# A change to a kernel

A Trainium2 kernel in raw Bass. Each change is traced through the code before it is run; then its result is given, and at the end why.

## The inputs

From the reference program:

~~~python
kernel_name = 'mk_flamingo_gated_d2_seqx_r4_423b48'
~~~

The reference program's inputs, by name, type and shape:

~~~text
x: float32 [8, 256, 512]
ctx_2048: float32 [8, 256, 512]
mask_BxS2_bk0: bool [8, 256]
g_xattn: float32 [2]
g_ffn: float32 [2]
L0_xattn_ssm_kernel: float32 [32, 512]
L0_xattn_D: float32 [32]
L0_ffn_w1: float32 [1408, 512]
L0_ffn_w2: float32 [1408, 512]
L0_ffn_w3: float32 [512, 1408]
L1_ffn_w1: float32 [2048, 512]
L1_ffn_w2: float32 [2048, 512]
L1_ffn_w3: float32 [512, 2048]
~~~

## The kernel

This version passes the check below. Parts that the changes do not touch are left out, as marked.

~~~python
from contextlib import ExitStack
import concourse.bass as bass
from concourse import mybir
ALU = mybir.AluOpType
ACT = mybir.ActivationFunctionType
F32 = mybir.dt.float32
BF16 = mybir.dt.bfloat16
FP16 = mybir.dt.float16
U8 = mybir.dt.uint8
AX = mybir.AxisListType
P = 128
MAGIC = 1.5 * 2.0 ** 23
QMAX = 127.0
TINY = 1e-5
LN_EPS = 1e-5
NEG = -1e30
USCALE = 256.0
GSIZE = 64
def flamingo_two_layers(nc, x, ctx_in, mask, g_xattn, g_ffn, ssm, dskip, a_w1, a_w2, a_w3, b_w1, b_w2, b_w3, out):
    B, C, L = x.shape
    H = ssm.shape[0]
    E = C // H
    LB = L // P
    HALVES = C // P
    NT = B * HALVES
    FA = a_w1.shape[0]
    FB = b_w1.shape[0]
    JA, JB = FA // P, FB // P
    NPAIR = E * (E + 1) // 2
    PAIR0 = [sum(E - c for c in range(d)) for d in range(E)]
    HB = H * B
    G = 2
    GB = G * B
    STEPS = H // G
    assert L == 512 and C == 256 and E == 8 and FA % P == 0 and FB % 512 == 0
    with ExitStack() as ctx:
        def sb(name, shape, dt=F32):
            return ctx.enter_context(nc.sbuf_tensor(name, shape, dt))
        def sem(name):
            return ctx.enter_context(nc.semaphore(name))
# ... lines 41 to 46 stand in the diff
        stats = sb("stats", [P, NT, 6])
        mv = sb("mv", [P, NT, 2])
        rstd = sb("rstd", [P, NT])
        var_eps = sb("var_eps", [P, NT])
        st0 = sb("st0", [P, 2, 6])
        ag0 = sb("ag0", [P, 2, 2])
        ve0 = sb("ve0", [P, 2])
        rs0 = sb("rs0", [P, 2])
        neg_half = sb("neg_half", [P, NT])
        a_abs = sb("a_abs", [P, 3, JA])
        b_abs = sb("b_abs", [P, 3, JB])
        tot = sb("tot", [P, 8])
        a_mean = sb("a_mean", [P, 4])
        a_inv = sb("a_inv", [P, 4])
        a_fac = sb("a_fac", [P, 4])
        b_fac = sb("b_fac", [P, 4])
        d_sb = sb("d_sb", [H, 1])
        W0 = 3 * JA * L // 2
        S0 = W0
        arena = sb("phase_space", [P, S0 + 27200])
        def view(off, shape, dt=F32):
            n = 1
            for s in shape:
                n *= s
            words = n if dt == F32 else n // 2
            v = arena[:, off:off + words]
            if dt != F32:
                v = v.bitcast(dt)
            if len(shape) == 1:
                return v
            names = "abcd"[:len(shape)]
            return v.rearrange(f"p ({' '.join(names)}) -> p {' '.join(names)}", **dict(zip(names, shape)))
        a_wT = [view(0, [LB, FA], BF16), view(LB * FA // 2, [LB, FA], BF16), view(LB * FA, [JA, L], BF16)]
        qT = view(S0, [LB, HB, E])
        o = S0 + LB * HB * E
        toep = [view(o + s * G * L, [G, L]) for s in range(2)]
        o += 2 * G * L
        NKV = LB * GB * NPAIR
        kv = [view(o + s * NKV, [LB, GB, NPAIR]) for s in range(2)]
        o += 2 * NKV
        y_sb = [view(o + s * NKV, [LB, GB, NPAIR]) for s in range(2)]
        o += 2 * NKV
        prod = view(o, [LB, GB, E * E])
# ... lines 90 to 97 stand in the diff
        c_in = [view(o + s * L, [L]) for s in range(4)]
        o += 4 * L
        xh_l = [view(o + s * L, [L]) for s in range(4)]
        b_wT = [view(S0, [LB, FB], FP16), view(S0 + LB * FB // 2, [LB, FB], FP16),
                view(S0 + LB * FB, [JB, L], FP16)]
        S1 = S0 + 3 * JB * L // 2
        o = S0 + LB * HB * E
        res = [view(o + s * LB * P, [LB, P]) for s in range(2)]
        o += 2 * LB * P
        fa_h = [view(o + s * FA, [FA]) for s in range(2)]
        o += 2 * FA
        fa_t = [view(o + s * FA, [FA]) for s in range(2)]
        o += 2 * FA
        fa_hT = [view(o + s * FA // 2, [JA, P], BF16) for s in range(2)]
        o += FA
        fa_s = [view(o + s * 512, [512]) for s in range(2)]
        o += 2 * 512
        fa_xh = [view(o + s * L, [L]) for s in range(2)]
        o += 2 * L
        fa_q = [view(o + s * L, [L]) for s in range(2)]
        o += 2 * L
        fa_qT = [view(o + s * L // 2, [LB, P], BF16) for s in range(2)]
        o += L
        sm = view(o, [2, 16])
        o += 32
        assert o <= S0 + 27200, o - S0
        o = S1
        at_xh = [view(o + s * L, [L]) for s in range(2)]
        o += 2 * L
        at_xT = [view(o + s * LB * C, [LB, C]) for s in range(2)]
        o += 2 * LB * C
        at_mem = [view(o + s * HALVES * L, [HALVES, L]) for s in range(2)]
        o += 2 * HALVES * L
        at_v = [view(o + s * C, [C]) for s in range(4)]
        o += 4 * C
        at_p = [view(o + s * C, [C]) for s in range(4)]
        o += 4 * C
        at_pT = [view(o + s * C, [HALVES, P]) for s in range(2)]
        o += 2 * C
        mask_u8 = view(o, [B * C // 2], BF16).bitcast(U8)
        o += B * C // 4
        asm = view(o, [2, 16])
        o += 32
        valid = view(o, [B])
        o += B
# ... lines 143 to 148 stand in the diff
        NGX, NGH = L // GSIZE, FB // GSIZE
        o = S1
        fb_h = [view(o + s * FB, [FB]) for s in range(2)]
        o += 2 * FB
        fb_t = [view(o + s * FB, [FB]) for s in range(2)]
        o += 2 * FB
        fb_hT = [[view(o + (2 * s + part) * FB // 2, [JB, P], FP16) for part in range(2)] for s in range(2)]
        o += 2 * FB
        fb_sm = view(o, [2, 16])
        o += 32
        fb_gx = [view(o + s * 4 * NGX, [4, NGX]) for s in range(2)]
        o += 8 * NGX
        fb_gh = [view(o + s * 4 * NGH, [4, NGH]) for s in range(2)]
        o += 8 * NGH
        assert o <= S0 + 27200
        o = 0
        fb_s = [view(o + s * 512, [512]) for s in range(2)]
        o += 2 * 512
        fb_xh = [view(o + s * L, [L]) for s in range(2)]
        o += 2 * L
        fb_q = [view(o + s * L, [L]) for s in range(2)]
        o += 2 * L
        fb_qT = [[view(o + (2 * s + part) * L // 2, [LB, P], FP16) for part in range(2)] for s in range(2)]
        o += 2 * L
        assert o <= W0
        psum = ctx.enter_context(nc.psum_tensor("psum", [P, 8, 512], F32))
        def bank(i):
# ... lines 176 to 181 stand in the diff
        x_t = x.rearrange("b (u p) l -> (b u) p l", p=P)
        c_t = ctx_in.rearrange("b (u p) l -> (b u) p l", p=P)
        out_t = out.rearrange("b (u p) l -> (b u) p l", p=P)
        a_unit = [w.rearrange("(j p) (k c) -> j p k c", p=P, c=P) for w in (a_w1, a_w2)] \
            + [a_w3.rearrange("(k p) (j c) -> j p k c", p=P, c=P)]
        b_unit = [w.rearrange("(j p) (k c) -> j p k c", p=P, c=P) for w in (b_w1, b_w2)] \
            + [b_w3.rearrange("(k p) (j c) -> j p k c", p=P, c=P)]
        def a_dest(w, j):
            return a_wT[w][:, j, :].rearrange("p (k c) -> p k c", c=P) if w == 2 else a_wT[w][:, :, bass.ts(j, P)]
        def b_dest(w, j):
            return b_wT[w][:, j, :].rearrange("p (k c) -> p k c", c=P) if w == 2 else b_wT[w][:, :, bass.ts(j, P)]
        def rounds(eng, count, body):
            body(0, True)
            with eng.Fori(1, count) as i:
                body(i, False)
        def tiles(eng, body, count=NT):
            for k in range(2):
                body(k, k, True)
            with eng.Fori(1, count // 2) as i:
                for k in range(2):
                    body(i * 2 + k, k, False)
        def pipeline(eng, step, start=-1, ahead=2):
            for n in range(start, 4):
                step(n, n % 2, n)
            with eng.Fori(2, (NT - ahead) // 2) as i:
                for k in range(2):
# ... lines 208 to 233 left out
        s_const = sem("constants_set")
# ... lines 235 to 239 left out
        s_rstd = sem("rstd_done")
        s_ctp = sem("context_transposed")
        s_ctcp = sem("context_copied")
        s_xh = sem("xh_ready")
        s_xtp = sem("x_transposed")
        s_xtcp = [sem(f"x_copied{i}") for i in range(2)]
        with nc.Block() as block:
            @block.sync
            def _(sp):
                for i in range(4):
                    sp.dma_start(x_sb[:, 4 * i:4 * i + 4, :],
                                 x_t[4 * i:4 * i + 4].rearrange("n p l -> p n l")).then_inc(s_x[i], 16)
                def load(i, first):
                    for k in range(4):
                        if not first:
                            sp.wait_ge(s_ctp, i * 4 + (k - 3))
                        sp.dma_start(c_in[k], c_t[i * 4 + k]).then_inc(s_c[k], 16)
                rounds(sp, NT // 4, load)
            @block.gpsimd
            def _(pool):
                nc.gpsimd.memset(kpad_sb[:, L:L + P], 0.0).then_inc(s_kz, 1)
                nc.gpsimd.memset(ident[:, :], 0.0).then_inc(s_id, 1)
                nc.gpsimd.memset(ones[:, :], 1.0).then_inc(s_const, 1)
                nc.gpsimd.memset(magic[:, 0:1], MAGIC).then_inc(s_const, 1)
                nc.gpsimd.memset(magic[:, 1:2], -MAGIC).then_inc(s_const, 1)
                nc.gpsimd.memset(neg_half[:, :], -0.5).then_inc(s_const, 1)
# ... lines 266 to 271 stand in the diff
            @block.tensor
            def _(pe):
                pe.wait_ge(s_const, 5)
                def context(i, first):
                    for k in range(4):
                        pe.wait_ge(s_c[k], i * 16 + 16)
                        if not (first and k < 2):
                            pe.wait_ge(s_ctcp, i * 4 + (k - 1))
                        for lb in range(LB):
                            last = nc.tensor.transpose(bank4(k % 2)[:, lb, :], c_in[k][:, lb * P:lb * P + P],
                                                       ident[:, :])
                        last.then_inc(s_ctp, 1)
                def normed(i, first):
                    for k in range(4):
                        pe.wait_ge(s_xh, i * 4 + (k + 1))
                        if not first:
                            pe.wait_ge(s_xtcp[k % 2], i * 2 + (k // 2 - 1))
                        for lb in range(LB):
                            last = nc.tensor.transpose(bank4(2 + k)[:, lb, :], xh_l[k][:, lb * P:lb * P + P],
                                                       ident[:, :])
                        last.then_inc(s_xtp, 1)
                rounds(pe, NT // 4, context)
                rounds(pe, NT // 4, normed)
            x_cols = qT[:, :, :, :].rearrange("p l (h b) e -> p l h b e", b=B)
            def x_out(i, k):
                return x_cols[:, :, (k % 2) * (H // 2):(k % 2 + 1) * (H // 2), i * 2 + k // 2, :]
            def x_from(k):
                return bank4(2 + k).rearrange("p l (h e) -> p l h e", e=E)
            @block.scalar
            def _(act):
# ... lines 302 to 313 left out
                with act.Fori(0, NT // 4) as i:
                    for k in range(4):
                        act.wait_ge(s_ctp, i * 4 + (k + 1))
                        h0 = (k % HALVES) * (H // 2)
                        nc.scalar.activation(ctx_cols[:, :, h0:h0 + H // 2, i * 2 + k // 2, :],
                                             bank4(k % 2).rearrange("p l (h e) -> p l h e", e=E), ACT.Copy
                                             ).then_inc(s_ctcp, 1)
                with act.Fori(0, NT // 4) as i:
                    for k in (1, 3):
                        act.wait_ge(s_xtp, i * 4 + (k + 1))
                        nc.scalar.activation(x_out(i, k), x_from(k), ACT.Copy).then_inc(s_xtcp[1], 1)
# ... lines 325 to 339 left out
                def normed(i, first):
                    for k in range(4):
                        if not first:
                            dve.wait_ge(s_xtp, i * 4 + (k - 3))
                        nc.vector.tensor_scalar(backwards(xh_l[k]),
                                                x_sb[:, i * 4 + k, :].rearrange("p (l c) -> p l c", c=P),
                                                mv[:, i * 4 + k, 0:1], rstd[:, bass.ds(i * 4 + k, 1)],
                                                ALU.subtract, ALU.mult).then_inc(s_xh, 1)
                    for k in (0, 2):
                        dve.wait_ge(s_xtp, i * 4 + (k + 1))
                        nc.vector.tensor_copy(x_out(i, k), x_from(k)).then_inc(s_xtcp[0], 1)
                rounds(dve, NT // 4, normed)
        SUMS = 4
        B0 = STEPS - JA
        PER = -(-JA // SUMS)
        s_tp = [sem(f"toeplitz_loaded{i}") for i in range(2)]
        s_kv = sem("kv_ready")
        s_y = sem("y_summed")
        s_yc = sem("y_copied")
        s_prod = sem("products_ready")
        s_out = sem("heads_done")
        s_w = [sem(f"weight_loaded{i}") for i in range(6)]
        s_abs = sem("abs_summed")
        s_red = sem("abs_reduced")
        s_tot = sem("totals_ready")
# ... lines 365 to 373 stand in the diff
                step(n, n % 2, n)
            with eng.Fori((B0 + 1) // 2, STEPS // 2) as i:
                for k in range(2):
                    step(i * 2 + k, k, STEPS)
        def sum_units(at):
            return [(j, w) for j in range(PER * at, min(JA, PER * at + PER)) for w in range(3)] if at < SUMS else []
        with nc.Block() as block:
            @block.sync
            def _(sp):
                for j in range(JA):
                    for w in range(3):
                        if j >= 2:
                            sp.wait_ge(s_abs, 3 * (j - 2) + w + 1)
                        sp.dma_start(w_in[3 * (j % 2) + w], a_unit[w][j]).then_inc(s_w[3 * (j % 2) + w], 16)
# ... lines 388 to 394 stand in the diff
            @block.gpsimd
            def _(pool):
                def pairs(n, k, first):
                    if not first:
                        pool.wait_ge(s_y, n * (G * LB) - G * LB)
                    for d in range(E):
                        w = E - d
                        last = nc.gpsimd.tensor_tensor(
                            kv[k][:, :, :, PAIR0[d]:PAIR0[d] + w],
                            ctxT[:, :, bass.ds(n * GB, GB), 0:w],
                            ctxT[:, :, bass.ds(n * GB, GB), d:E], ALU.mult)
                    last.then_inc(s_kv, 1)
                tiles(pool, pairs, STEPS)
            @block.tensor
            def _(pe):
                def conv(n, k, at):
                    first = at < 2
                    pe.wait_ge(s_kv, n + 1)
                    pe.wait_ge(s_tp[k], (n // 2 + 1) * 16 if at < STEPS else n * 8 + (16 - 8 * k))
                    for h in range(G):
                        for lo in range(LB):
                            if not (first and k == 0 and h == 0):
                                pe.wait_ge(s_yc, n * (G * LB) + (h * LB + lo + 1 - LB))
                            for li in range(lo + 1):
                                last = nc.tensor.matmul(
                                    bank(lo)[:, 0:B * NPAIR], toep[k][:, h, (LB - 1 - lo + li) * P:(LB - lo + li) * P],
# ... lines 421 to 433 stand in the diff
                        nc.tensor.matmul(bank(4)[:, 0:3], ones[:, :], tot[:, 0:3], start=True, stop=True
                                         ).then_inc(s_tot, 1)
                conv_steps(pe, conv)
            @block.scalar
            def _(act):
                def load_taps(g, k):
                    rows = kpad[bass.ds(g * G, G), :]
                    act.dma_start(toep[k], bass.AP(rows.tensor, rows.offset, [[1, P], [P + L, G], [1, L]])
                                  ).then_inc(s_tp[k], 16)
                def sum_unit(j, w):
                    s = 3 * (j % 2) + w
                    act.wait_ge(s_w[s], 16 * (j // 2 + 1))
# ... lines 446 to 458 stand in the diff
                        for lo in range(LB):
                            u = h * LB + lo
                            act.wait_ge(s_y, n * (G * LB) + (u + 1))
                            if at >= 2 and u == 0:
                                act.wait_ge(s_prod, n - 1)
                            nc.scalar.activation(y_sb[k][:, lo, h * B:(h + 1) * B, :].rearrange("p b c -> p (b c)"),
# ... lines 465 to 478 stand in the diff
                    copies(n, k, at)
                    if at < STEPS:
                        load_taps(n + 2, k)
                load_taps(0, 0)
                load_taps(1, 1)
                for n in range(B0 + 1):
                    step(n, n % 2, n)
                with act.Fori((B0 + 1) // 2, STEPS // 2 - 1) as i:
                    for k in range(2):
                        copies(i * 2 + k, k, STEPS)
                        load_taps(i * 2 + (k + 2), k)
                for n in (STEPS - 2, STEPS - 1):
                    copies(n, n % 2, STEPS)
            @block.vector
            def _(dve):
                def contract(n, k, at):
                    if at == SUMS:
                        dve.wait_ge(s_tot, 1)
                        nc.vector.tensor_scalar(a_mean[:, 0:3], bank(4)[:, 0:3], 1.0 / (FA * L), TINY,
                                                ALU.mult, ALU.max).then_inc(s_mean, 1)
                        dve.wait_ge(s_mean, 1)
                        nc.vector.reciprocal(a_inv[:, 0:3], a_mean[:, 0:3]).then_inc(s_inv, 1)
                        nc.vector.tensor_scalar(a_fac[:, 0:3], a_mean[:, 0:3], 1.0 / QMAX, None, ALU.mult
                                                ).then_inc(s_fac, 1)
                        dve.wait_ge(s_fac, 1)
# ... lines 504 to 509 left out
                    for d in range(E):
                        w = E - d
                        y_d = y_sb[k][:, :, :, PAIR0[d]:PAIR0[d] + w]
                        lo = E * d
                        last = nc.vector.tensor_tensor(prod[:, :, :, lo:lo + (E + 1) * (w - 1) + 1:E + 1],
# ... lines 515 to 521 left out
                                            AX.X, ALU.add).then_inc(s_out, 1)
                conv_steps(dve, contract)
        NCA = [(c, min(512, FA - c)) for c in range(0, FA, 512)]
        GA = [(c, min(4, JA - c)) for c in range(0, JA, 4)]
        f_ve = sem("a_var_eps")
        f_rs = sem("a_rstd")
        s_rp = sem("result_gathered")
        s_rt = sem("result_transposed")
        s_r0 = sem("residual0_done")
        f_s0 = sem("x_stats_steps")
        f_rs0 = sem("x_rstd")
        f_x = sem("a_x_steps")
        f_hs = sem("a_h_steps")
        f_bn = sem("a_bn")
        f_mv = sem("a_mean_var")
        f_q = sem("a_x_rounded")
        f_qt = sem("a_x_transposed")
        f_qe = sem("a_x_copied")
        f_up = sem("a_up_done")
        f_si = sem("a_silu_done")
        f_h = sem("a_h_done")
        f_t = sem("a_h_rounded")
        f_ht = sem("a_h_transposed")
        f_he = sem("a_h_copied")
        f_dn = sem("a_down_done")
        f_r = sem("a_residual_done")
# ... lines 548 to 553 stand in the diff
        with nc.Block() as block:
            @block.gpsimd
            def _(pool):
                with pool.Fori(0, NT // 2) as i:
                    for k in range(2):
                        pool.wait_ge(f_s0, i * 6 + (3 * k + 3))
                        nc.gpsimd.tensor_tensor(rs0[:, k:k + 1], ve0[:, k:k + 1], neg_half[:, 0:1], ALU.pow
                                                ).then_inc(f_rs0, 1)
                rstd_pow(pool, f_ve, f_rs)
            @block.tensor
            def _(pe):
                def turn_x(n, k):
                    pe.wait_ge(f_q, n + 1)
                    if not isinstance(n, int) or n >= 1:
                        pe.wait_ge(f_qe, n)
                    for c in range(LB):
                        last = nc.tensor.transpose(bank4(0)[:, c, :], fa_q[k][:, c * P:c * P + P], ident[:, :])
                    last.then_inc(f_qt, 1)
                def turn_hidden(n, k, g, first):
                    g0, w = GA[g]
                    pe.wait_ge(f_t, n + 1)
                    if not (first and g == 0):
                        pe.wait_ge(f_he, n * NGA + g)
                    for c in range(w):
                        last = nc.tensor.transpose(bank4(1)[:, c, :], fa_t[k][:, (g0 + c) * P:(g0 + c + 1) * P],
                                                   ident[:, :])
                    last.then_inc(f_ht, 1)
                def down(n, k, first):
                    if not first:
                        pe.wait_ge(f_r, n)
                    for g, (g0, w) in enumerate(GA):
                        pe.wait_ge(f_he, n * NGA + (g + 1))
                        for c in range(g0, g0 + w):
                            last = nc.tensor.matmul(bank(6), fa_hT[k][:, c, :], a_wT[2][:, c, :],
                                                    start=(c == 0), stop=(c == JA - 1))
# ... lines 589 to 599 left out
                def turn_result(n, k, first):
# ... lines 601 to 603 left out
                    for lb in range(LB):
                        last = nc.tensor.transpose(bank4(7)[:, lb, :], res[k][:, lb, :], ident[:, :])
# ... lines 606 to 621 left out
                assert NGA == NCH
                pipeline(pe, step, start=-3, ahead=4)
            @block.scalar
            def _(act):
                cols = qT[:, :, :, :].rearrange("p l (h b) e -> p l h b e", b=B)
                def gather(n, b, k, first):
                    if not first:
                        act.wait_ge(s_rt, n - 1)
                    nc.scalar.activation(res[k].rearrange("p l (h e) -> p l h e", e=E),
                                         cols[:, :, k * (H // 2):(k + 1) * (H // 2), b, :], ACT.Copy
                                         ).then_inc(s_rp, 1)
                def round_x(n, k, first):
# ... lines 634 to 636 left out
                    nc.scalar.activation(fa_q[k], fa_xh[k], ACT.Identity, bias=magic[:, 0:1], scale=sm[:, k, 3:4]
                                         ).then_inc(f_q, 1)
                def silu(n, k, c, first):
# ... lines 640 to 643 left out
                    nc.scalar.activation(fa_s[c % 2][:, 0:w], bank(2 + 2 * (c % 2))[:, 0:w], ACT.Silu,
                                         scale=sm[:, k, 4:5]).then_inc(f_si, 1)
                def copy_h(n, k, g):
                    g0, w = GA[g]
                    act.wait_ge(f_ht, n * NGA + (g + 1))
                    nc.scalar.activation(fa_hT[k][:, g0:g0 + w, :], bank4(1)[:, 0:w, :], ACT.Identity,
                                         bias=magic[:, 1:2]).then_inc(f_he, 1)
                def round_h(n, k):
                    act.wait_ge(f_hs, n * 5 + 4)
                    nc.scalar.activation(fa_t[k], fa_h[k], ACT.Identity, bias=magic[:, 0:1], scale=sm[:, k, 8:9]
# ... lines 654 to 678 left out
            def _(dve):
# ... lines 680 to 709 left out
                def copy_x(n, k):
                    dve.wait_ge(f_qt, n + 1)
                    nc.vector.tensor_scalar(fa_qT[k], bank4(0), MAGIC, None, ALU.subtract).then_inc(f_qe, 1)
# ... lines 713 to 765 left out
                        tile_stats(NT - 1)
                        mean_var(dve, f_bn, NT, f_mv, f_ve)
                pipeline(dve, step, start=-3, ahead=4)
        SC = 1.0 / float(L) ** 0.5
        c_mk = sem("mask_loaded")
        c_m01 = sem("mask_01")
        c_neg = sem("mask_neg")
        c_val = sem("valid_rows")
        c_vg = sem("valid_gated")
        c_ve = sem("c_var_eps")
        c_rs = sem("c_rstd")
        c_mem = [sem(f"memory_loaded{i}") for i in range(2)]
        c_xh = sem("c_xh")
        c_xt = sem("c_x_transposed")
        c_xe = sem("c_x_copied")
        c_m = sem("mask_and_max_steps")
        c_ws = sem("row_weight_steps")
        c_bn = sem("c_bn")
        c_mv = sem("c_mean_var")
        c_sc = sem("scores_done")
        c_ex = sem("exp_done")
        c_pt = sem("probs_transposed")
        c_pe = sem("probs_copied")
        c_ro = sem("readout_done")
        c_r = sem("c_residual_done")
# ... lines 791 to 803 stand in the diff
                             .to_broadcast([P, B * C])).then_inc(c_mk, 16)
                def load(i, k, first):
                    if not first:
                        sp.wait_ge(c_ro, i * 2 - 2)
                    sp.dma_start(at_mem[k], ctx_in[i].rearrange("(u p) l -> p u l", p=P)).then_inc(c_mem[k], 16)
                for b in range(2):
                    load(b, b, True)
                    for j in range(HALVES * b, HALVES * b + HALVES):
                        unit(j, j == 0)
                with sp.Fori(1, B // 2) as i:
                    for k in range(2):
                        load(i * 2 + k, k, False)
                        for u in range(HALVES):
                            unit(i * 4 + (k * HALVES + u), False)
            @block.gpsimd
            def _(pool):
                rstd_pow(pool, c_ve, c_rs)
            @block.tensor
            def _(pe):
                ctx_cols = ctxT[:, :, :, :].rearrange("p l (h b) e -> p l h b e", b=B)
                def turn_x(n, k, first):
                    pe.wait_ge(c_xh, n + 1)
                    if not first:
                        pe.wait_ge(c_xe, n - 1)
                    for c in range(LB):
                        last = nc.tensor.transpose(bank4(k)[:, c, :], at_xh[k][:, c * P:c * P + P], ident[:, :])
                    last.then_inc(c_xt, 1)
                def scores(n, k, b, first):
                    pe.wait_ge(c_xe, n + 1)
                    if not first:
                        pe.wait_ge(c_m, n * 2 - 3)
                    dst = bank(2 + k)[:, 0:C].rearrange("p (h e) -> p h e", e=E)
                    for c in range(LB):
                        last = nc.tensor.matmul(dst, at_xT[k][:, c, 0:P], ctx_cols[:, c, :, b, :],
                                                start=(c == 0), stop=(c == LB - 1))
                    last.then_inc(c_sc, 1)
                def turn_p(n, k4, first):
                    pe.wait_ge(c_ex, n + 1)
                    if not first:
                        pe.wait_ge(c_pe, n)
                    for c in range(HALVES):
                        last = nc.tensor.transpose(bank4(4)[:, c, :], at_p[k4][:, c * P:c * P + P], ident[:, :])
                    last.then_inc(c_pt, 1)
                def readout(n, k4, first, loaded):
                    pe.wait_ge(c_pe, n + 1)
                    pe.wait_ge(c_mem[k4 // 2], loaded)
                    if not first:
                        pe.wait_ge(c_r, n - 1)
                    for c in range(HALVES):
                        last = nc.tensor.matmul(bank(5 + k4 % 2), at_pT[k4 % 2][:, c, :], at_mem[k4 // 2][:, c, :],
# ... lines 854 to 864 stand in the diff
                        scores(n, k4 % 2, b, at < 2)
                        turn_w(n, 0, at == 0)
                    if 1 <= at <= NT:
                        turn_p(n - 1, (k4 - 1) % 4, at == 1)
                    if at < NT - 1:
                        turn_x(n + 1, 1 - k4 % 2, at + 1 < 2)
                    if at < NT:
                        turn_w(n, 1, at == 0)
                    if 2 <= at <= NT + 1:
                        readout(n - 2, (k4 - 2) % 4, at <= 3, loaded)
                    if at < NT:
                        turn_w(n, 2, at == 0)
                turn_x(0, 0, True)
                for n in range(4):
                    step(n, n, n // 2, 16, n)
                with pe.Fori(1, NT // 4 - 1) as i:
                    for k4 in range(4):
                        step(i * 4 + k4, k4, i * 2 + k4 // 2, i * 16 + (16 if k4 >= 2 else 0), 5)
# ... lines 883 to 889 stand in the diff
                def copy_x(n, k, first):
                    act.wait_ge(c_xt, n + 1)
                    if not first:
                        act.wait_ge(c_sc, n - 1)
                    nc.scalar.activation(at_xT[k][:, :, 0:P], bank4(k), ACT.Copy).then_inc(c_xe, 1)
                def softmax(n, k4, first):
                    act.wait_ge(c_m, n * 2 + 2)
                    if not first:
                        act.wait_ge(c_pt, n - 3)
                        act.wait_ge(c_ws, n * 2 - 6)
                    nc.scalar.activation(at_p[k4], at_v[k4], ACT.Exp, bias=asm[:, 0, k4:k4 + 1],
                                         accum_out=asm[:, 0, 4 + k4:5 + k4]).then_inc(c_ex, 1)
                def copy_p(n, k, first):
                    act.wait_ge(c_pt, n + 1)
# ... lines 904 to 924 stand in the diff
                with act.Fori(1, NT // 4 - 1) as i:
                    for k4 in range(4):
                        step(i * 4 + k4, k4, 5)
                for n in range(NT - 4, NT + 1):
                    step(n, n % 4, n)
            @block.vector
            def _(dve):
                dve.wait_ge(c_mk, 16)
                nc.vector.tensor_copy(at_m01, mask_u8.rearrange("p (b c) -> p b c", b=B)).then_inc(c_m01, 1)
                dve.wait_ge(c_m01, 1)
                nc.vector.tensor_scalar(at_neg, at_m01, 1.0, -NEG, ALU.subtract, ALU.mult).then_inc(c_neg, 1)
                nc.vector.tensor_reduce(valid, at_m01, AX.X, ALU.max).then_inc(c_val, 1)
                dve.wait_ge(c_val, 1)
                nc.vector.tensor_scalar(valid, valid, gates[:, 1:2], None, ALU.mult).then_inc(c_vg, 1)
                dve.wait_ge(c_vg, 1)
                dve.wait_ge(c_neg, 1)
                def norm(n, k, first):
                    if not first:
                        dve.wait_ge(c_xt, n - 1)
                    nc.vector.tensor_scalar(at_xh[k], x_sb[:, n, :], mv[:, n, 0:1], rstd[:, bass.ds(n, 1)],
                                            ALU.subtract, ALU.mult).then_inc(c_xh, 1)
                def masked(n, k4, b, first):
                    dve.wait_ge(c_sc, n + 1)
                    if not first:
                        dve.wait_ge(c_ex, n - 3)
# ... lines 950 to 969 left out
                def b_sums(n, w):
                    wait_apart(dve, f_w[w], n * 16 + 16)
                    nc.vector.tensor_reduce(b_abs[:, w, bass.ds(n, 1)], b_in[w].rearrange("p a b -> p (a b)"),
# ... lines 973 to 997 left out
                dve.wait_ge(f_wa, 3 * JB)
# ... lines 999 to 1005 left out
        NGB = JB // 4
# ... lines 1007 to 1024 left out
        with nc.Block() as block:
            @block.sync
            def _(sp):
                with sp.Fori(0, NT // 2) as i:
                    for k in range(2):
                        sp.wait_ge(g_r, i * 2 + (k + 1))
                        sp.dma_start(out_t[i * 2 + k], x_sb[:, i * 2 + k, :]).then_inc(g_st[k], 16)
                for k in range(2):
                    sp.wait_ge(g_st[k], 16 * (NT // 2))
            @block.tensor
            def _(pe):
                def turn_x(n, k):
# ... lines 1037 to 1039 left out
                    for c in range(LB):
                        last = nc.tensor.transpose(bank4(0)[:, c, :], fb_q[k][:, c * P:c * P + P], ident[:, :])
# ... lines 1042 to 1051 left out
                def turn_hidden(n, k, g, first):
# ... lines 1053 to 1055 left out
                    for c in range(4):
                        last = nc.tensor.transpose(bank4((1, 7)[g % 2])[:, c, :],
                                                   fb_t[k][:, (4 * g + c) * P:(4 * g + c + 1) * P], ident[:, :])
                    last.then_inc(h_t, 1)
                def down(n, k, first):
                    if not first:
                        pe.wait_ge(g_r, n)
                    for g in range(NGB):
                        pe.wait_ge(h_lo, n * NGB + (g + 1))
                        for c in range(4 * g, 4 * g + 4):
                            for part in range(2):
                                last = nc.tensor.matmul(bank(6), fb_hT[k][part][:, c, :], b_wT[2][:, c, :],
                                                        start=(c == 0 and part == 0), stop=(c == JB - 1 and part == 1))
# ... lines 1069 to 1082 left out
                assert NCB == NGB
                pipeline(pe, step)
            @block.scalar
            def _(act):
                def round_x(n, k):
                    act.wait_ge(g_x, n * 10 + 10)
                    nc.scalar.activation(fb_q[k], fb_q[k], ACT.Identity, bias=magic[:, 0:1]).then_inc(g_q, 1)
                def high_x(n, k):
# ... lines 1091 to 1093 left out
                    nc.scalar.activation(fb_qT[k][0], bank4(0), ACT.Copy).then_inc(g_hi, 1)
                def silu(n, k, c, first):
# ... lines 1096 to 1098 left out
                    nc.scalar.activation(fb_s[c % 2], bank(2 + 2 * (c % 2)), ACT.Silu,
                                         scale=fb_sm[:, k, 2:3]).then_inc(g_si, 1)
                def high_h(n, k, g, first):
# ... lines 1102 to 1104 left out
                    nc.scalar.activation(fb_hT[k][0][:, 4 * g:4 * g + 4, :], bank4((1, 7)[g % 2]), ACT.Copy
                                         ).then_inc(h_hi, 1)
                def round_h(n, k):
                    act.wait_ge(h_x, n * 9 + 9)
                    nc.scalar.activation(fb_t[k], fb_t[k], ACT.Identity, bias=magic[:, 0:1]).then_inc(h_q, 1)
# ... lines 1110 to 1128 left out
            def _(dve):
# ... lines 1130 to 1165 left out
                def low_x(n, k):
                    dve.wait_ge(g_hi, n + 1)
                    nc.vector.tensor_tensor(fb_qT[k][1], bank4(0), fb_qT[k][0], ALU.subtract).then_inc(g_lo, 1)
# ... lines 1169 to 1187 left out
                def low_h(n, k, g):
                    dve.wait_ge(h_hi, n * NGB + (g + 1))
                    nc.vector.tensor_tensor(fb_hT[k][1][:, 4 * g:4 * g + 4, :], bank4((1, 7)[g % 2]),
# ... lines 1191 to 1238 left out
~~~

## The check

Each version is built for the chip and then run in the instruction-level simulator with its race detector on. The run must end, and the outputs must be finite and agree with the reference within bounds. A version can fail by a data race, a semaphore race, a deadlock, NaN or inf, wrong values, a read of memory that it has not written, or a refusal by the build. The simulator fills memory that was never written with NaN and refuses most reads of bytes that still belong to an earlier tile.

## Change 1, to the kernel above

~~~diff
--- before.py
+++ after.py
@@ -41,6 +41,8 @@
         x_sb = sb("x_sb", [P, NT, L])
         ctxT = sb("ctxT", [P, LB, HB, E])
         ident = sb("ident", [P, P])
+        ident_bf = sb("ident_bf", [P, P], BF16)
+        ident_h = sb("ident_h", [P, P], FP16)
         ones = sb("ones", [P, P])
         magic = sb("magic", [P, 2])
         gates = sb("gates", [P, 4])
@@ -90,8 +92,8 @@
         o += LB * GB * E * E
         w_in = [view(o + s * 512, [4, P]) for s in range(6)]
         o += 6 * 512
-        w_rnd = view(o, [4, P])
-        assert o + 512 <= S0 + 27200
+        w_tern = [view(o - (3 - w) * 512, [4, P], BF16) for w in range(3)]
+        assert o <= S0 + 27200
         taps = view(0, [L])[0:H, :]
         kpad_sb = view(L, [L + P])[0:H, :]
         o = S0 + LB * HB * E
@@ -143,6 +145,8 @@
         assert o <= S0 + 27200, o - S0
         b_in = [view(o + s * 512, [4, P]) for s in range(3)]
         o += 3 * 512
+        b_sign = [view(o + s * 256, [4, P], FP16) for s in range(3)]
+        o += 3 * 256
         assert o <= S0 + 27200, o - S0
         at_m01 = view(0, [B, C])
         at_neg = view(B * C, [B, C])
@@ -176,6 +180,8 @@
             return psum[:, i, :]
         def bank4(i):
             return psum[:, i, :].rearrange("p (k c) -> p k c", k=4)
+        def bank8(i, dt):
+            return psum[:, i, :].bitcast(dt).rearrange("p (k c) -> p k c", c=P)
         def backwards(v):
             return bass.AP(v.tensor, v.offset + P - 1, [v.ap[0], [P, LB], [-1, P]])
         kpad = nc.dram_tensor("kpad", [H, P + L], F32, kind="Internal").ap()
@@ -266,6 +272,9 @@
                 pool.wait_ge(s_id, 1)
                 nc.gpsimd.affine_select(out=ident[:, :], in_=ident[:, :], compare_op=ALU.not_equal, fill=1.0,
                                         base=0, pattern=[[-1, P]], channel_multiplier=1).then_inc(s_const, 1)
+                pool.wait_ge(s_const, 5)
+                nc.gpsimd.tensor_copy(ident_bf[:, :], ident[:, :]).then_inc(s_const, 1)
+                nc.gpsimd.tensor_copy(ident_h[:, :], ident[:, :]).then_inc(s_const, 1)
                 pool.wait_ge(s_const, 5)
                 pool.wait_ge(s_ve, 1)
                 nc.gpsimd.tensor_tensor(rstd[:, :], var_eps[:, :], neg_half[:, :], ALU.pow).then_inc(s_rstd, 1)
@@ -365,9 +374,10 @@
         s_mean = sem("a_mean_done")
         s_fac = sem("a_fac_done")
         s_inv = sem("a_inv_done")
+        s_rnd = sem("weight_rounded")
+        s_sgn = sem("weight_clipped")
         s_wtp = sem("weight_transposed")
-        s_rnd = sem("weight_rounded")
-        s_sgn = sem("weight_written")
+        s_wcp = sem("weight_written")
         assert B0 > SUMS and B0 % 2 == 1
         def conv_steps(eng, step):
             for n in range(B0 + 1):
@@ -388,7 +398,7 @@
                 def values(j, first):
                     for w in range(3):
                         if not first:
-                            sp.wait_ge(s_wtp, j * 3 + (w - 2))
+                            sp.wait_ge(s_sgn, j * 3 + (w - 2))
                         sp.dma_start(w_in[w], a_unit[w][j]).then_inc(s_w[w], 16)
                 sp.wait_ge(s_abs, 3 * JA)
                 rounds(sp, JA, values)
@@ -421,13 +431,14 @@
                                     kv[k][:, li, h * B:(h + 1) * B, :].rearrange("p b c -> p (b c)"),
                                     start=(li == 0), stop=(li == lo))
                             last.then_inc(s_y, 1)
-                            if at >= B0 and h * LB + lo in (1, 3, 5):
-                                w = (h * LB + lo) // 2
-                                pe.wait_ge(s_w[w], (n - B0 + 1 + (JA + 1) // 2) * 16)
+                            if at >= B0 and h * LB + lo in (3, 5, 7):
+                                w = (h * LB + lo) // 2 - 1
+                                pe.wait_ge(s_sgn, (n - B0) * 3 + (w + 1))
                                 if at > B0:
-                                    pe.wait_ge(s_rnd, (n - B0) * 3 + (w - 2))
+                                    pe.wait_ge(s_wcp, (n - B0) * 3 + (w - 2))
                                 for c in range(4):
-                                    last = nc.tensor.transpose(bank4(5 + w)[:, c, :], w_in[w][:, c, :], ident[:, :])
+                                    last = nc.tensor.transpose(bank8(5 + w, BF16)[:, c, :], w_tern[w][:, c, :],
+                                                               ident_bf[:, :])
                                 last.then_inc(s_wtp, 1)
                     if at == SUMS:
                         pe.wait_ge(s_red, 3)
@@ -446,13 +457,17 @@
                     nc.scalar.activation(w_in[s], w_in[s], ACT.Abs, accum_out=a_abs[:, w, j:j + 1]).then_inc(s_abs, 1)
                 def round_unit(n, w, at):
                     j = n - B0
-                    act.wait_ge(s_wtp, j * 3 + (w + 1))
-                    if at > B0 or w:
-                        act.wait_ge(s_sgn, j * 3 + w)
-                    nc.scalar.activation(w_rnd, bank4(5 + w), ACT.Identity, bias=magic[:, 0:1], scale=a_inv[:, w:w + 1]
+                    act.wait_ge(s_w[w], (j + 1 + (JA + 1) // 2) * 16)
+                    nc.scalar.activation(w_in[w], w_in[w], ACT.Identity, bias=magic[:, 0:1], scale=a_inv[:, w:w + 1]
                                          ).then_inc(s_rnd, 1)
+                    if at > B0:
+                        act.wait_ge(s_wtp, j * 3 + (w - 2))
                     act.wait_ge(s_rnd, j * 3 + (w + 1))
-                    nc.scalar.activation(a_dest(w, j), w_rnd, ACT.Sign, bias=magic[:, 1:2]).then_inc(s_sgn, 1)
+                    nc.scalar.activation(w_tern[w], w_in[w], ACT.Sign, bias=magic[:, 1:2]).then_inc(s_sgn, 1)
+                def write_unit(n, w):
+                    act.wait_ge(s_wtp, (n - B0) * 3 + (w + 1))
+                    nc.scalar.activation(a_dest(w, n - B0), bank8(5 + w, BF16)[:, 0:4, :], ACT.Copy
+                                         ).then_inc(s_wcp, 1)
                 def copies(n, k, at):
                     units = sum_units(at)
                     for h in range(G):
@@ -465,14 +480,16 @@
                                                  bank(lo)[:, 0:B * NPAIR], ACT.Copy).then_inc(s_yc, 1)
                             for j, w in units[u * len(units) // 8:(u + 1) * len(units) // 8]:
                                 sum_unit(j, w)
-                            if at == B0 and u == 2:
+                            if at == B0 and u == 0:
                                 act.wait_ge(s_inv, 1)
-                            if at >= B0 and u in (2, 4, 6):
-                                round_unit(n, u // 2 - 1, at)
+                            if at >= B0 and u in (0, 2, 4):
+                                round_unit(n, u // 2, at)
+                            if at >= B0 and u in (4, 6, 7):
+                                write_unit(n, (u - 3) // 2 if u < 7 else 2)
                     if at == SUMS - 1:
                         act.wait_ge(s_abs, 3 * JA)
                         for w in range(3):
-                            nc.scalar.activation(w_rnd[:, 0, 0:JA], a_abs[:, w, :], ACT.Copy,
+                            nc.scalar.activation(w_in[5][:, 0, 0:JA], a_abs[:, w, :], ACT.Copy,
                                                  accum_out=tot[:, w:w + 1]).then_inc(s_red, 1)
                             act.wait_ge(s_red, w + 1)
                 def step(n, k, at):
@@ -548,6 +565,7 @@
         f_w = [sem(f"b_unit_loaded{i}") for i in range(3)]
         f_wt = sem("b_unit_transposed")
         f_ws = sem("b_unit_signed")
+        f_wc = sem("b_unit_copied")
         f_wa = sem("b_unit_summed")
         NCH = len(NCA)
         NGA = len(GA)
@@ -791,13 +809,15 @@
         t_red = sem("b_abs_reduced")
         t_tot = sem("b_totals")
         t_fac = sem("b_factors")
+        def sign_place(w):
+            return bank8((7, 7, 4)[w], FP16)[:, (0, 4, 4)[w]:(4, 8, 8)[w], :]
         with nc.Block() as block:
             @block.sync
             def _(sp):
                 def unit(j, first):
                     for w in range(3):
                         if not first:
-                            sp.wait_ge(f_wt, j * 3 + (w - 2))
+                            sp.wait_ge(f_ws, j * 3 + (w - 2))
                             sp.wait_ge(f_wa, j * 3 + (w - 2))
                         sp.dma_start(b_in[w], b_unit[w][j]).then_inc(f_w[w], 16)
                 sp.dma_start(mask_u8, mask.rearrange("b c -> (b c)").rearrange("(a n) -> a n", a=1)
@@ -854,11 +874,11 @@
                                                 start=(c == 0), stop=(c == HALVES - 1))
                     last.then_inc(c_ro, 1)
                 def turn_w(j, w, first):
-                    pe.wait_ge(f_w[w], j * 16 + 16)
-                    if not (first and w == 0):
-                        pe.wait_ge(f_ws, j * 3 + w)
+                    pe.wait_ge(f_ws, j * 3 + (w + 1))
+                    if not first:
+                        pe.wait_ge(f_wc, j * 3 + (w - 2))
                     for c in range(4):
-                        last = nc.tensor.transpose(bank4(7)[:, c, :], b_in[w][:, c, :], ident[:, :])
+                        last = nc.tensor.transpose(sign_place(w)[:, c, :], b_sign[w][:, c, :], ident_h[:, :])
                     last.then_inc(f_wt, 1)
                 def step(n, k4, b, loaded, at):
                     if at < NT:
@@ -883,7 +903,7 @@
                 for n in range(NT - 4, NT + 2):
                     step(n, n % 4, n // 2, ((n - 2) // 4 + 1) * 16, n)
                 pe.wait_ge(t_red, 1)
-                pe.wait_ge(f_ws, 3 * JB)
+                pe.wait_ge(f_wc, 3 * JB)
                 nc.tensor.matmul(bank(7)[:, 0:3], ones[:, :], tot[:, 4:7], start=True, stop=True).then_inc(t_tot, 1)
             @block.scalar
             def _(act):
@@ -904,21 +924,31 @@
                     if not first:
                         act.wait_ge(c_ro, n - 1)
                     nc.scalar.activation(at_pT[k], bank4(4)[:, 0:HALVES, :], ACT.Copy).then_inc(c_pe, 1)
-                def sign_w(j, w):
+                def sign_w(j, w, first):
+                    act.wait_ge(f_w[w], j * 16 + 16)
+                    if not first:
+                        act.wait_ge(f_wt, j * 3 + (w - 2))
+                    nc.scalar.activation(b_sign[w], b_in[w], ACT.Sign).then_inc(f_ws, 1)
+                def copy_w(j, w):
                     act.wait_ge(f_wt, j * 3 + (w + 1))
-                    nc.scalar.activation(b_dest(w, j), bank4(7), ACT.Sign).then_inc(f_ws, 1)
+                    nc.scalar.activation(b_dest(w, j), sign_place(w), ACT.Copy).then_inc(f_wc, 1)
                 def step(n, k4, at):
                     k = k4 % 2
                     if at < NT:
-                        sign_w(n, 0)
+                        sign_w(n, 1, at == 0)
+                        copy_w(n, 0)
                     if 1 <= at <= NT:
                         copy_p(n - 1, 1 - k, at - 1 < 2)
                     if at < NT - 1:
                         copy_x(n + 1, 1 - k, at + 1 < 2)
                     if at < NT:
-                        sign_w(n, 1)
+                        sign_w(n, 2, at == 0)
+                        copy_w(n, 1)
                         softmax(n, k4, at < 4)
-                        sign_w(n, 2)
+                        if at < NT - 1:
+                            sign_w(n + 1, 0, False)
+                        copy_w(n, 2)
+                sign_w(0, 0, True)
                 copy_x(0, 0, True)
                 for n in range(4):
                     step(n, n, n)
~~~

### Trace

1. Hunks in order.
- New SBUF `ident_bf` (BF16), `ident_h` (FP16).
- `w_rnd` removed; `w_tern[w]` is a BF16 view at `o - (3 - w) * 512`.
- New `b_sign[s]`, 256 words each, after `b_in`.
- `bank8(i, dt)`: a PSUM bank bitcast to 2-byte elements, shape [P, 8, 128].
- GpSimd copies `ident` into both new identities, incrementing `s_const`.
- Semaphore `s_wcp` added.
- SP `values` waits on `s_sgn` in place of `s_wtp`.
- PE transposes `w_tern[w]` into banks 5 to 7 at units 3, 5, 7.
- ACT `round_unit` works in place on `w_in[w]` and signs into `w_tern[w]`; `write_unit` is new.
- Dummy output of the `s_red` activation moves to `w_in[5]`.
- Semaphore `f_wc` added; `sign_place(w)` maps w to bank 7 low half, bank 7 high half, bank 4 high half.
- SP `unit` waits on `f_ws`; PE `turn_w` and the totals matmul wait on `f_wc`; ACT splits into `sign_w` and `copy_w`.

2. Identities. `wait_ge(s_const, 5)` follows four memsets and `affine_select`, all on GpSimd, so both copies read a finished `ident`. The other printed `s_const` waits stay at 5, which the fifth increment meets. The new identities are first read in later `nc.Block()` sections, the same boundary that phase reuse of `arena` rests on. Every partition is written before use.

3. Aliasing of `w_tern`. After `o += 6 * 512`, `o - (3 - w) * 512` is the start of `w_in[3 + w]`; 512 BF16 elements take 256 words. Is `w_in[3..5]` still in use at step B0? Its last readers are the `sum_unit` Abs activations for odd j, covered by `act.wait_ge(s_abs, 3 * JA)` at `at == SUMS - 1`. The dummy write to `w_in[5][:, 0, 0:JA]` is followed by `act.wait_ge(s_red, w + 1)`. `B0 > SUMS` puts all of it before the first Sign. `values` loads only `w_in[0..2]`.

4. Phase A counts, j = n - B0. Slots 0 to 2 received (JA+1)//2 even-j loads, so `s_w[w] >= (j + 1 + (JA + 1) // 2) * 16` is load j. The SP load j waits for `s_sgn >= 3j + w - 2`, the Sign of (j-1, w), the last reader of `w_in[w]`. The Sign for (j, w) waits for `s_wtp >= 3j + w - 2`, the PE read of `w_tern[w]` in j-1, and for `s_rnd`. PE waits for `s_sgn >= 3j + w + 1` and `s_wcp >= 3j + w - 2`, the copy out of bank 5+w. `write_unit` maps u=4 to w=0, u=6 to w=1, u=7 to w=2, so `s_wcp` counts in w order. Progress: ACT rounds at u=0, 2, 4 after `s_y` for that u; PE needs them at u=3, 5, 7, and ACT's write at u=4 needs the PE transpose at u=3, which needs only the round at u=0. No cycle. Each w owns one bank; banks 0 to 3 hold the convolution and bank 4 the totals. The `Fori` bodies pass `at = STEPS > B0`, so every guard is active there. Rounding before the transpose gives the same -1, 0, 1 values, exact in BF16.

5. Legality. The Trainium skill, PSUM — Partial Sum Buffer, states that transposes write the input dtype uncast, and that 2-byte outputs land correctly with unit step, even runs and 4-byte aligned starts. Runs of 128 at multiples of 256 bytes satisfy that. ACT reads of 2-byte PSUM are legal.

6. Space for `b_sign`. B, FA and FB are not fixed by the kernel's own lines, so offsets are symbolic. `S1 - S0 = 768 * JB`. `turn_w` uses tile index n as j with n < NT, and the totals wait is `3 * JB`, which implies JB = NT; `x_sb` loads 4 x 4 tiles, so NT = 16, B = 8. S1 - S0 = 12288 words. Then 1024 + 2048 + 2048 + 1024 + 1024 + 512 + 512 + 32 + 8 = 8232, giving 20520; plus 1536 and 768 gives 22824, under 27200.

7. Bank 7 is now shared by w=0 (bytes 0 to 1023) and w=1 (bytes 1024 to 2047). The old `turn_w` waited for `f_ws >= 3j + w`, the previous reader of bank 7; the new one waits only for `f_wc >= 3j + w - 2`, the previous j's copy of the same w.
Trip j=0. ACT order: `sign_w(0,0)`, `copy_x(0)`, `sign_w(0,1)`, `copy_w(0,0)`, `copy_x(1)`, `sign_w(0,2)`, `copy_w(0,1)`. PE order: `turn_x(0)`, `scores(0)`, `turn_w(0,0)`, `turn_x(1)`, `turn_w(0,1)`, `turn_w(0,2)`.
`turn_w(0,1)` needs `f_ws >= 2` only, given by `sign_w(0,1)`, which precedes `copy_w(0,0)` on ACT. `copy_w(0,0)` needs `f_wt >= 1`. Does anything order the PE write of bank 7 high against the ACT read of bank 7 low? Between `turn_w(0,0)` and `turn_w(0,1)` PE waits only on `c_xh >= 2` from DVE (`first` skips `c_xe`). `norm(1)` skips its wait too, and no printed DVE line waits on `f_wc`. Nothing ties the two.

8. Middle trip j=5. PE before `turn_w(5,1)` waits for `c_xe >= 6` (`copy_x(5)`, ACT step 4), `c_ex >= 5`, `c_pe >= 4`, `f_ws >= 17` (`sign_w(5,1)`) and `f_wc >= 14` (`copy_w(4,1)`). All precede `copy_w(5,0)`, which would be `f_wc = 16`. The pair stays unordered on every trip, the last included. The same PSUM page states that a TensorE write and a ScalarE read on one bank and quadrant collide even at disjoint columns, and that guarding is by bank, not address. Both accesses span 128 partitions.

9. Reverse direction. `turn_w(j+1,0)` waits for `f_ws >= 3j + 4`, `sign_w(j+1,0)`, which comes after `copy_w(j,1)` on the ACT queue; `f_wc >= 3j + 1` covers only `copy_w(j,0)`. The wait on `f_ws` covers `copy_w(j,1)` too, so this direction is ordered, unlike step 7.

10. Bank 4. `turn_p` writes `bank4(4)[:, 0:2, :]`, bytes 0 to 1023; `sign_place(2)` is bytes 1024 to 2047. `turn_p(n)` in PE step n+1 waits for `c_ex >= n + 1` and `c_pe >= n`. On ACT, `softmax(n)` precedes `copy_w(n,2)`, so `turn_p(n)` can write bank 4 while `copy_w(n,2)` reads it. First case: `turn_p(0)` against `copy_w(0,2)`. `turn_w(n,2)` against `copy_p(n-1)` has `sign_w(n,2)` after it on ACT. A second bank conflict, later than the first.

11. Remaining SBUF edges. `b_in[w]` reload waits for `f_ws` and `f_wa` of j-1; `b_sign[w]` rewrite waits for `f_wt >= 3j + w - 2`. The totals matmul waits for `f_wc >= 3 * JB`. `wait_apart` and the DVE step lie in omitted lines. ACT's `copy_w(n,2)` needs `turn_w(n,2)`, behind `readout(n-2)`, whose `c_pe` was given in ACT step n-1, so no cycle shows.

12. Weighing. Phase A closes on every edge, and byte ranges in phase C are disjoint, so values would be right apart from collisions. The first fault met is the unordered PE transpose into bank 7 high against `copy_w(0,0)` reading bank 7 low, present on every trip, followed by the bank 4 pair. The forecast is a PSUM bank conflict reported as a data race; a pass would need a detector that compares bytes only.

Verdict before the run: it fails with a data race (chance of passing: 14 in 100).

### Result

The version failed with a data race.

~~~text
PsumBankConflict: PSUM bank conflict (core 0): Activation READ(psum) and the earlier PE WRITE(psum) both use PSUM bank 7, partitions 0-31, and nothing orders them: the earlier instruction is PE instruction #1465 and engine Activation is only synchronized with PE instructions through #1457.
Prior Instruction I-3869 :  PE Matmult out=[dt.float16@psum_set+8064:[[8192, 128], [1, 128]]] in=[dt.float16@ident_h_set:[[128, 128], [1, 128]], dt.float16@phase_space_set+61904:[[71296, 128], [1, 128]]] start_tensor_calc=True stop_tensor_calc=True is_transpose=True tile_size=(128, 128) tile_position=(0, 0)  update:S[b_unit_transposed]++1
Current Instruction I-4460 : ACT Activation wait:S[b_unit_transposed]>=1 out=[dt.float16@phase_space_set+16896:[[71296, 128], [2048, 4], [1, 128]]] in=[dt.float16@psum_set+7168:[[8192, 128], [1, 512]], 0, 1, 0] func=ActivationFunctionType.Copy  update:S[b_unit_copied]++1
~~~

## Trying a fix

Steps 7 and 10 already found it: PE #1465, the last transpose of `turn_w(0, 1)`, writes the high half of bank 7 while `copy_w(0, 0)`, holding only `b_unit_transposed` >= 1, reads the low half. The slip repeats in bank 4. Bank 7 alone, handed over copy by copy, mends both.

~~~diff
--- before.py
+++ after.py
@@ -811,5 +811,5 @@
         t_fac = sem("b_factors")
         def sign_place(w):
-            return bank8((7, 7, 4)[w], FP16)[:, (0, 4, 4)[w]:(4, 8, 8)[w], :]
+            return bank8(7, FP16)[:, 4 * (w % 2):4 * (w % 2) + 4, :]
         with nc.Block() as block:
             @block.sync
@@ -876,6 +876,6 @@
                 def turn_w(j, w, first):
                     pe.wait_ge(f_ws, j * 3 + (w + 1))
-                    if not first:
-                        pe.wait_ge(f_wc, j * 3 + (w - 2))
+                    if not (first and w == 0):
+                        pe.wait_ge(f_wc, j * 3 + w)
                     for c in range(4):
                         last = nc.tensor.transpose(sign_place(w)[:, c, :], b_sign[w][:, c, :], ident_h[:, :])
~~~

Each `turn_w(j, w)` now waits for all 3j + w earlier copies, so no transpose writes bank 7 before its last reader is done, and bank 4 holds only probabilities. The new risk is a deadlock: `turn_w(n, 1)` needs `copy_w(n, 0)` and `turn_w(n, 2)` needs `copy_w(n, 1)`, both of which need only transposes and signs issued earlier. The left-out DVE lines remain the main doubt; space and the total of 3 * JB stay unchanged. Chance of passing: 88 in 100.

The patched version passed the check.

The pass confirms that the waits close without deadlock and the values hold; the patched version was not run on a chip. It cures the fault, giving up bank 4 and the overlap of a bank 7 copy with the next transpose. The bank move and the wait were not tested apart. "both of which need only transposes and signs issued earlier" is false: `copy_w(n, 1)` also queues behind `copy_p` and `copy_x`, whose waits include `c_ro` and `c_sc`.

## Why change 1 failed

The rule that decides the case is in the Trainium skill, PSUM — Partial Sum Buffer: two engines that access one bank and quadrant at the same time collide at any address, with status 1004 and mostly wrong reads. A chip would be harmed whenever the two accesses overlap in time (not run). Before the change, `pe.wait_ge(f_ws, j * 3 + w)` made each transpose into bank 7 follow the previous read of it.

The trace in hindsight. Step 7 decided it and named the exact pair; steps 8 and 10 hold on the printed lines.

Step 4 says the transpose at u=3 "needs only the round at u=0". For `at > B0` it also waits for `s_wcp >= 3j - 2`; the no-cycle finding stands.

Step 6 inferred JB = 16 and a `b_sign` base of 22056 words past S0. The output stride 2048 and the offset 61904 in the message confirm both. Steps 7, 8 and 11 rested partly on the omitted DVE step order; the message settles this for trip 0 only.

The failing run settles step 12's doubt: between these two engines the checker compares PSUM bank and partitions, not bytes. It stopped before the bank 4 conflict of step 10. The patched version lacks that conflict, since signs no longer use bank 4.

To carry over. When a change packs several TensorE outputs into halves of one PSUM bank, check that each write is ordered against every ScalarE or VectorE access to that bank in the quadrants it writes, not only against the accesses to its own bytes.
